# A change to a kernel

A Trainium2 kernel in raw Bass. Each change is traced through the code before it is run; then its result is given, and at the end why.

## The inputs

From the reference program:

~~~python
kernel_name = 'mk_gnn_resnorm_d2_gnn_r16_25a2c8'
~~~

The reference program's inputs, by name, type and shape:

~~~text
x: float32 [3125, 256]
src: int32 [103125]
dst: int32 [103125]
L0_gnn_Wq: float32 [256, 256]
L0_gnn_bq: float32 [256]
L0_gnn_Wk: float32 [256, 256]
L0_gnn_bk: float32 [256]
L0_gnn_Wv: float32 [256, 256]
L0_gnn_bv: float32 [256]
L0_gnn_Wp: float32 [256, 256]
L0_gnn_bp: float32 [256]
L0_gnn_ln_g: float32 [256]
L0_gnn_ln_b: float32 [256]
L0_gnn_W1: float32 [1024, 256]
L0_gnn_b1: float32 [1024]
L0_gnn_W2: float32 [256, 1024]
L0_gnn_b2: float32 [256]
L1_gnn_W_s: float32 [256, 256]
L1_gnn_W_t: float32 [256, 256]
L1_gnn_W_attn: float32 [1, 256]
L1_gnn_W_fc: float32 [256, 256]
L1_gnn_b_fc: float32 [256]
~~~

## The kernel

This version passes the check below. Parts that the changes do not touch are left out, as marked.

~~~python
from contextlib import ExitStack
import numpy as np
import concourse.bass as bass
from concourse import mybir
ALU = mybir.AluOpType
ACT = mybir.ActivationFunctionType
AX = mybir.AxisListType.X
F32 = mybir.dt.float32
BF16 = mybir.dt.bfloat16
I32 = mybir.dt.int32
I16 = mybir.dt.int16
P = 128
N_NODES = 3125
C = 256
H = 8
HD = C // H
FF = 4 * C
KC = C // P
NF = FF // P
E_DRAWN = 50000
N_EDGES = 2 * E_DRAWN + N_NODES
W = -(-N_NODES // P)
# ... lines 23 to 33 left out
FLIGHT = 5
# ... lines 35 to 39 left out
BLOCKS = -(-T // G)
PARTS = 3
# ... lines 42 to 49 left out
NB = 5
ROOM = W * 3 * CW // 2
BATCHES = W // NB
# ... lines 53 to 62 left out
def build(nc, io):
    ctx = ExitStack()
    with ctx:
# ... lines 66 to 71 left out
        def dram(name, shape, dt=F32):
            return nc.dram_tensor(name, shape, dt, kind="Internal").ap()
# ... lines 74 to 94 left out
        wqkv = sb("wqkv", [P, KC, 3 * C])
# ... lines 96 to 100 left out
        bqkv = sb("bqkv", [P, 3 * C])
# ... lines 102 to 146 left out
        stage = slots[:, 0:6 * 2 * C].rearrange("p (j c) -> p j c", j=6)
# ... lines 148 to 171 left out
        xt = tr
# ... lines 173 to 222 left out
        px = psum("px", [P, 6, 512])
# ... lines 224 to 228 left out
        s_const = sem("s_const")
        s_small = sem("s_small")
        s_qkv = sem("s_qkv")
# ... lines 232 to 236 left out
        tab_pe = sem("tab_pe")
        part_out = sem("part_out")
# ... lines 239 to 246 left out
        xt_in = [sem(f"xt_in{s}") for s in range(NB)]
        xt_used = sem("xt_used")
        qkv_out = sem("qkv_out")
        kv_row_ready = sem("kv_row_ready")
        kv_stored = [sem(f"kv_stored{s}") for s in range(NB)]
# ... lines 252 to 273 left out
        xy_in = [sem(f"xy_in{it}") for it in range(BATCHES)]
# ... lines 275 to 298 left out
        sp_seen, act_seen = sem("sp_seen"), sem("act_seen")
        dve_seen = sem("dve_seen")
# ... lines 301 to 319 left out
        QKV = [
# ... lines 321 to 323 left out
        SMALL = [
            (iota[:], io["c_iota"]), (ident[:], io["c_ident"]), (iota_n[:], io["c_iotan"]), (lanes[:], io["c_lanes"]),
            (tcon[:], io["c_tcon"]), (visit, io["c_visit"]), (vtab[:, 2 * VISITS:3 * VISITS], io["c_parity"]),
            (attn[:], io["attn"].partition_broadcast(P)),
        ]
        CONSTS = [
            (wp[:], io["wp"].rearrange("(k p) n -> p k n", p=P)),
            (w1[:], io["w1"].rearrange("(k p) n -> p k n", p=P)),
            (w2[:], io["w2"].rearrange("(k p) n -> p k n", p=P)),
            (wst[:], io["wst"].rearrange("(k p) n -> p k n", p=P)),
            (wfc[:], io["wfc"].rearrange("(k p) n -> p k n", p=P)),
            (bp[:], io["bp"].partition_broadcast(P)),
            (b1[:], io["b1"]), (b2[:], io["b2"].partition_broadcast(P)),
            (bfc[:], io["bfc"].partition_broadcast(P)), (lng[:], io["lng"]), (lnb[:], io["lnb"]),
        ]
        CONST_ALL = 16 * len(CONSTS)
        FIELDS = {"tile": (0, T - 1), "node": (1, N_NODES - WN), "parity": (2, 1)}
        def visit_value(eng, field, v):
            row, top = FIELDS[field]
            return eng.value_load(vtab[0:1, bass.ds(v + row * VISITS, 1)], min_val=0, max_val=top)
        def visit_registers(eng, name, *fields):
            regs = [eng.alloc_register(f"{name}_{field}") for field in fields]
            def fetch(v):
                for field, reg in zip(fields, regs):
                    eng.reg_load(reg, vtab[0:1, bass.ds(v + FIELDS[field][0] * VISITS, 1)])
# ... lines 349 to 383 left out
        EARLY = (PAIRS + 1) // 2
# ... lines 385 to 395 left out
        NP_ORDER = [(name, it) for it in range(BATCHES) for name in ("xy", "xm", "xr", "xrb")]
        for it in range(BATCHES):
            more = it + 1 < BATCHES
# ... lines 399 to 416 left out
        def q_rows(it):
            return wide[:, it % 2 * NB:(it % 2 + 1) * NB, 0:C]
# ... lines 419 to 424 left out
        late = px[:, 5, 0:C]
# ... lines 426 to 430 left out
        free_at, NBLK = kv_at + P, BLOCKS * PARTS
        ones = spare[:, free_at - P:free_at]
        block_rows = spare[0:NBLK, free_at:free_at + PIECE * P].bitcast(I32)
        small_at = free_at + PIECE * P
        block_ends = spare[0:NBLK, small_at:small_at + 2]
        block_diag = spare[0:NBLK, small_at + 2:small_at + 2 + 2 * NBLK].rearrange("p (a k) -> p a k", a=2)
        block_at = small_at + 2 + 2 * NBLK
        block_n = spare[:, block_at:block_at + 2 * BLOCKS].rearrange("p (a k) -> p a k", a=2)
# ... lines 439 to 454 left out
        GRAPH = [(src_i[:], io["src"]), (dst_i[:], io["dst"]), (dst_rows, io["dst_r"].rearrange("(b p) e -> p b e", p=P)),
                 (src_rows, io["src_r"].rearrange("(b p) e -> p b e", p=P)),
                 (block_rows, io["dst_r"][0:BLOCKS * G, :].rearrange("(k t) e -> k (t e)", t=PIECE))]
        GRAPH_ALL = 16 * len(GRAPH)
        TABLES = {"blocks": 24, "linked": 53, "past": 55, "read": 56}
        @block.sync
        def _(sp):
            for dst_ap, src_ap in GRAPH:
                sp.dma_start(dst_ap, src_ap).then_inc(s_graph, 16)
# ... lines 464 to 474 stand in the diff
            sp.dma_start(lo_rows.rearrange("(b p) e -> p b e", p=P), lo_early).then_inc(lo_stored, 16)
            for c in range(THIRDS):
                sp.sem_inc(x_out[c], 1)
            sp.wait_ge(vtab_done, 1)
            total = visit_count(sp)
            def edge_pass(L):
                width = CW if L else C
                all_parts = (L + 1) * (W // NB) * 16 + 1
                def indices(tile, c):
                    sp.dma_start(idx[:, c * S:(c + 1) * S], io["src"][:, bass.ds(tile + c * S, S)]).then_inc(idx_in[L][c], 16)
                def rows(tile, h):
                    sp.dma_start(drow[:, h].rearrange("p j e -> p (j e)"),
                                 dst_short[bass.ds(tile + h * R, R), :].rearrange("j e -> (j e)").partition_broadcast(P)).then_inc(drow_in[L][h], 16)
                def node_parts(node, parity):
                    sp.dma_start(visit_rows[:, bass.ds(parity, 1), 0:width].rearrange("p o c -> p (o c)"),
                                 part_rows[bass.ds(node, P), 0:width]).then_inc(node_in[L], 16)
                def fetched(v, pairs):
                    for p in pairs:
                        landed(sp, L, total, v, p)
                        sp.sem_inc(sp_seen, 1)
                def features_out(v, tile, c):
                    fetched(v, STREAMED[c])
                    sp.wait_ge(x_out[c - 1], v * 16 + (17 if c else 1))
                    sp.sem_inc(sp_seen, 1)
                    sp.dma_start(x_edges[:, bass.ds((tile + c * SPAN) * C, STREAM[c] * C)].rearrange("p (j c) -> p j c", j=STREAM[c]),
                                 proj_kept[c][:, 0:STREAM[c], CW:ROW]).then_inc(x_out[c], 16)
                def products_out(v):
                    node = visit_value(sp, "node", v)
                    sp.wait_ge(wp_act, v * 2 + 3)
                    sp.sem_inc(sp_seen, 1)
                    sp.wait_ge(y_stored, v * 16 + 1)
                    sp.sem_inc(sp_seen, 1)
                    sp.dma_start(y_rows[bass.ds(node, P), :], y_stage).then_inc(y_stored, 16)
# ... lines 508 to 514 left out
                def visit(v, earlier=None):
# ... lines 516 to 518 left out
                    for h in range(HALVES):
                        sp.wait_ge(far[L], v * HALVES + h + 2)
                        sp.sem_inc(sp_seen, 1)
# ... lines 522 to 527 left out
                        if h == 0:
                            sp.wait_ge(expd[L], v * PAIRS + PAIRS)
                            sp.sem_inc(sp_seen, 1)
                            sp.wait_ge(node_in[L], v * 16 + 16)
                            sp.sem_inc(sp_seen, 1)
# ... lines 533 to 537 left out
                def first_parts():
                    sp.wait_ge(part_out, L * (W // NB) * 16 + 17)
                    node_parts(0, 0)
                def run():
                    sp.wait_ge(part_out, all_parts)
                    if L == 0:
                        visit(0)
                        visit(1)
                        with sp.Fori(0, total - 2) as u:
                            visit(sp.snap(u + 2), u)
                        sp.wait_ge(slots_free[0], total * PAIRS + 6)
                        sp.sem_inc(sp_seen, 1)
                        sp.wait_ge(y_stored, most_stored(sp) * 16 + 1)
                        sp.sem_inc(sp_seen, 1)
# ... lines 552 to 556 left out
                        sp.sem_inc(sp_seen, 1)
# ... lines 558 to 561 left out
                    else:
                        with sp.Fori(0, total) as v:
                            visit(v)
                    for c in range(THIRDS):
                        sp.wait_ge(idx_in[L][c], total * 16 + 16)
                        sp.sem_inc(sp_seen, 1)
                    for h in range(HALVES):
                        sp.wait_ge(drow_in[L][h], total * 16 + 16)
                        sp.sem_inc(sp_seen, 1)
                    sp.wait_ge(node_in[L], total * 16 + 16)
                    sp.sem_inc(sp_seen, 1)
                return first_parts, run
            sp.wait_ge(lo_stored, 16)
            sp.wait_ge(short_stored, 16)
            def load_inputs(it):
                sp.dma_start(x_rooms[it], io["x"][it * NB * P:(it + 1) * NB * P, :].rearrange("(w p) c -> p w c", p=P)).then_inc(xy_in[it], 16)
            def load_sums(it):
                sp.dma_start(y_rooms[it], y_rows[it * NB * P:(it + 1) * NB * P, :].rearrange("(w p) c -> p w c", p=P)).then_inc(xy_in[it], 16)
            sp.wait_ge(xt_used, W + 1)
            load_inputs(0)
            sp.wait_ge(tables, 2)
            sp.dma_start(y_rows[N_NODES:NP, :].unsqueeze(0),
                         zeros[:, 0:C].unsqueeze(1).broadcast_to([1, NP - N_NODES, C])).then_inc(y_clear, 16)
            first_parts, first_pass = edge_pass(0)
            first_parts()
            sp.wait_ge(y_clear, 16)
# ... lines 588 to 590 left out
            sp.sem_inc(sp_seen, 1)
            load_sums(BATCHES - 1)
            def store_rows(it):
                for s in range(NB):
                    sp.wait_ge(ndot, it * NB + s + 2)
                    sp.sem_inc(sp_seen, 1)
                    sp.wait_ge(na, NAS["rows", it, s])
                    sp.sem_inc(sp_seen, 1)
                    sp.dma_start(proj_rows[bass.ds(it * (NB * P) + s * P, P), 0:CW], row[:, s]).then_inc(proj_stored, 16)
                    sp.dma_start(narrow_rows[bass.ds(it * (NB * P) + s * P, P), :], row[:, s]).then_inc(proj_stored, 16)
            def store_parts(it):
                sp.dma_start(part_rows[it * NB * P:(it + 1) * NB * P, :].rearrange("(s p) c -> p s c", p=P),
                             target_rows(it)).then_inc(part_out, 16)
            def keep(it):
                sp.wait_ge(nv, NVS["x1", it, NB - 1] + 1)
                sp.sem_inc(sp_seen, 1)
                sp.dma_start(proj_rows[bass.ds(it * (NB * P), NB * P), CW:ROW].rearrange("(s p) c -> p s c", p=P), hn[:]).then_inc(x1_in, 16)
            for it in range(BATCHES - 1):
# ... lines 609 to 617 left out
            sp.wait_ge(part_out, 2 * (W // NB) * 16 + 1)
            for c in range(THIRDS):
                sp.wait_ge(x_out[c], total * 16 + 1)
                sp.sem_inc(sp_seen, 1)
            sp.wait_ge(slots_free[1], total * PAIRS + PAIRS)
            sp.sem_inc(sp_seen, 1)
# ... lines 624 to 626 left out
            def stream(tile, c):
                sp.dma_start(x_streamed[c][:, 0:STREAM[c], :],
                             x_edges[:, bass.ds((tile + c * SPAN) * C, STREAM[c] * C)].rearrange("p (j c) -> p j c", j=STREAM[c])).then_inc(x_in[c], 16)
            def low_rows(tile):
                sp.dma_start(lo_row, lo_rows[bass.ds(tile, LOOKED), :].rearrange("(c j) e -> c (j e)", c=THIRDS)[:, 0:R * P].partition_broadcast(P)).then_inc(lo_in, 16)
            def indices(tile, c):
                at, n = 2 * GATHERED[c][0], 2 * len(GATHERED[c])
                sp.dma_start(idx[:, at:at + n], io["src"][:, bass.ds(tile + at, n)]).then_inc(idx_in[2][c], 16)
            def features(v):
                node = visit_value(sp, "node", v)
                sp.dma_start(x1_rows, proj_rows[bass.ds(node, P), CW:ROW]).then_inc(x1_row_in, 16)
            def output_out(v):
                node = visit_value(sp, "node", v)
                sp.wait_ge(gv, v * GV + GV)
                sp.sem_inc(sp_seen, 1)
                sp.wait_ge(out_stored, v * 16 + 1)
                sp.sem_inc(sp_seen, 1)
                sp.dma_start(io["out"][bass.ds(node, WN), :], out_stage[0:WN, :]).then_inc(out_stored, 16)
# ... lines 645 to 662 left out
            def visit(v, earlier=None):
                fetch(v + 1)
                after, = value()
                for c in range(THIRDS):
                    for p in GATHERED[c]:
                        sp.wait_ge(gathered_x[p], v * 32 + 32)
                        sp.sem_inc(sp_seen, 1)
# ... lines 670 to 672 left out
                    sp.sem_inc(sp_seen, 1)
# ... lines 674 to 677 left out
                sp.sem_inc(sp_seen, 1)
# ... lines 679 to 683 left out
            with sp.Fori(0, total - 2) as u:
# ... lines 685 to 688 left out
            sp.sem_inc(sp_seen, 1)
            for c in range(THIRDS):
                sp.wait_ge(x_in[c], total * 16)
                sp.sem_inc(sp_seen, 1)
            for c in (0, 1):
                sp.wait_ge(idx_in[2][c], total * 16)
                sp.sem_inc(sp_seen, 1)
            output_out(last_visit(sp))
            sp.wait_ge(out_stored, total * 16 + 1)
            sp.sem_inc(sp_seen, 1)
        @block.gpsimd
        def _(pool):
            pool.wait_ge(tables, 9)
            pool.partition_all_reduce(span_all[:].rearrange("p a w -> p (a w)"),
                                      span[:].rearrange("p a w -> p (a w)"), P,
                                      bass.bass_isa.ReduceOp.max).then_inc(span_red, 1)
            pool.wait_ge(vtab_done, 1)
            total = visit_count(pool)
            def gather_pair(L, p, out, rows, done):
                for i in (0, 1):
                    pool.indirect_dma_start(
                        out=out[:, i, :], out_offset=None, in_=rows,
                        in_offset=bass.IndirectOffsetOnAxis(ap=idx[:, 2 * p + i:2 * p + i + 1], axis=0)).then_inc(done, 16)
# ... lines 712 to 714 left out
            def gathers_kv():
                with pool.Fori(0, total) as v:
# ... lines 717 to 721 left out
            def gathers_proj():
                with pool.Fori(0, total) as v:
# ... lines 724 to 730 left out
            def gathers_x():
                with pool.Fori(0, total) as v:
# ... lines 733 to 737 left out
            for s in range(NB):
                pool.wait_ge(kv_stored[s], 16 * (W // NB) + 1)
            gathers_kv()
            pool.wait_ge(s_const, CONST_ALL)
            pool.sem_inc(npl, 1)
            for it in range(BATCHES):
# ... lines 744 to 760 left out
            pool.partition_all_reduce(rng_all[:], rng[:], P, bass.bass_isa.ReduceOp.max).then_inc(ep, 1)
# ... lines 762 to 764 left out
            with pool.If_ne(slow, 0):
                pool.wait_ge(slow_max, 1)
                pool.partition_all_reduce(node_max_all, node_max, P, bass.bass_isa.ReduceOp.max).then_inc(slow_all, 1)
                pool.wait_ge(slow_max, 2)
                pool.partition_all_reduce(node_max_all, node_max, P, bass.bass_isa.ReduceOp.add).then_inc(slow_all, 1)
            pool.wait_ge(feat_stored, 16 * NB)
# ... lines 771 to 778 stand in the diff
            pe.wait_ge(tables, TABLES["past"])
            pe.matmul(pa[:, 0:LOW], ones[0:W - 1, :], past[0:W - 1, 0:LOW], start=True, stop=True)
# ... lines 781 to 798 stand in the diff
            total = visit_count(pe)
            def expand(L, width, parity, v, p):
                if p == 0:
# ... lines 802 to 808 left out
                for i in (0, 1):
                    into = px[:, p % FLIGHT, i * C:i * C + width] if L == 0 else px[:, 2 * (p % RING) + i, 0:width]
                    mm = pe.matmul(into, hots_t[:, 2 * p + i, :], flat(visit_rows[:, bass.ds(parity, 1), 0:width]), start=True, stop=True)
                mm.then_inc(expd[L], 1)
            def sum_pair(v, p, earlier):
# ... lines 814 to 819 left out
                into = pa if p < EARLY else px[:, FLIGHT]
                for i, j in enumerate(flight(p)):
                    mm = pe.matmul(into[:, 0:C + H], onehot[:, j, :], sums_in[:, 2 * (p % FLIGHT) + i, :], start=(p % EARLY == 0 and i == 0), stop=True,
                                   skip_group_check=True)
                mm.then_inc(summed, 1)
# ... lines 825 to 827 left out
            def sums_transposed(v):
                pe.wait_ge(nd, v * ND + NDS["agg"])
                pe.wait_ge(wp_act, v * 2 + 1)
                for c in range(KC):
                    mm = pe.transpose(pn[:, c * P:(c + 1) * P], normed[:, c * P:(c + 1) * P], ident[:])
                mm.then_inc(wp_pe, 1)
            def sums_projected(v):
                pe.wait_ge(wp_act, v * 2 + 2)
                for c in range(KC):
                    mm = pe.matmul(pn[:, C:2 * C], tr[:, 0, c, :], wp[:, c, :], start=(c == 0), stop=(c == KC - 1))
                mm.then_inc(wp_pe, 1)
# ... lines 839 to 862 left out
            with pe.Fori(0, total - 2) as u:
# ... lines 864 to 867 left out
            def transposed(bank, rows_s):
                for c in range(KC):
                    mm = pe.transpose(bank[:, c * P:(c + 1) * P], rows_s[:, c * P:(c + 1) * P], ident[:])
                mm.then_inc(nt, 1)
# ... lines 872 to 877 left out
            def mlp_in(it, s):
# ... lines 879 to 883 left out
                for f in range(NF):
                    for c in range(KC):
                        mm = pe.matmul(px[:, 2 * (s % 2) + f // 4, (f % 4) * P:(f % 4 + 1) * P], w1[:, c, f * P:(f + 1) * P],
                                       hT[:, s, c, :], start=(c == 0), stop=(c == KC - 1))
                mm.then_inc(nt, 1)
            def mlp_out(it, s):
# ... lines 890 to 894 left out
                for f in range(NF):
                    mm = pe.matmul(px[:, 4 + s % 2, 0:C], hid[:, s % 2, f, :], w2[:, f, :], start=(f == 0), stop=(f == NF - 1))
                mm.then_inc(nt, 1)
            def x1_transposed(it):
                for s in range(NB):
# ... lines 900 to 902 left out
                    elif it + 1 < BATCHES:
                        pe.wait_ge(na, NAS["hT", it + 1, 3 + s])
                    transposed(tbank[(s + 1) % 2], hn[:, s])
            def projected(it):
                for s in range(NB):
                    pe.wait_ge(na, NAS["x1T", it, s])
                    for c in range(KC):
                        mm = pe.matmul(px[:, s, :], tr[:, s, c, :], wst[:, c, :], start=(c == 0), stop=(c == KC - 1))
                    mm.then_inc(nt, 1)
# ... lines 912 to 914 left out
            for it in range(BATCHES):
# ... lines 916 to 920 left out
                if it + 1 < BATCHES:
# ... lines 922 to 924 left out
            def denominators(v, g):
                if g == 0:
                    pe.wait_ge(dv, v + 1)
                for j in range(g * R, (g + 1) * R):
                    mm = pe.matmul(pn[:, 0:3 * W], lo_hot[:, :, j], hi_ex[:, :, :, j].rearrange("p a n -> p (a n)"),
                                   start=False, stop=True, skip_group_check=True)
                mm.then_inc(dpe, 1)
# ... lines 932 to 951 left out
            with pe.Fori(0, total - 2) as u:
# ... lines 953 to 955 left out
            def sum_rows(v, p):
# ... lines 957 to 962 left out
                for i in (0, 1):
                    mm = pe.matmul(into, weights[:, 2 * p + i, :], x_slots(p)[:, i, :], start=(i == 0 and p % EARLY == 0), stop=True,
                                   skip_group_check=True)
                mm.then_inc(slots_free[2], 1)
            def look(v):
                pe.wait_ge(low_hot, v + 1)
                for c in range(THIRDS):
                    for j in range(R):
                        mm = pe.matmul(px[:, c, j * 3 * W:(j + 1) * 3 * W], lo_t[:, c, j, :], recip3.rearrange("p a w -> p (a w)"), start=True, stop=True)
                mm.then_inc(looked, 1)
# ... lines 973 to 975 left out
            def out_transposed(w):
                pe.wait_ge(gv, w * GV + GVS["agg"])
                for c in range(KC):
                    mm = pe.transpose(pn[:, c * P:(c + 1) * P], agg[:, c * P:(c + 1) * P], ident[:])
                mm.then_inc(gt, 1)
            def out_projected(w):
                pe.wait_ge(ga, w * GA + GAS["aggT"])
                for c in range(KC):
                    mm = pe.matmul(pn[:, C:2 * C], tr[:, 0, c, :], wfc[:, c, :], start=(c == 0), stop=(c == KC - 1))
                mm.then_inc(gt, 1)
# ... lines 986 to 1003 left out
            with pe.Fori(0, total - 1) as u:
                sums(pe.snap(u + 1), u)
            out_transposed(last_visit(pe))
            out_projected(last_visit(pe))
        @block.scalar
# ... lines 1009 to 1016 stand in the diff
            for it in range(BATCHES):
                for s in range(NB):
                    act.wait_ge(kv_row_ready, it * NB + s + 1)
# ... lines 1020 to 1025 stand in the diff
            total = visit_count(act)
            for L in (0, 1):
                act.sem_inc(far[L], 1)
                act.sem_inc(hot_t[L], 1)
            act.sem_inc(hot[0], RING)
            def node_distances(L, v, h):
# ... lines 1032 to 1034 left out
                act.activation(hots_t[:, half(h), :], drow[:, h], ACT.Abs, bias=nn_tab[:, bass.ds(v, 1)]).then_inc(far[L], 1)
# ... lines 1036 to 1038 left out
            def edge_distances(t0, v, p):
                act.wait_ge(hot[0], v * PAIRS + p + 1)
                act.sem_inc(act_seen, 1)
                for i, j in enumerate(flight(p)):
                    ins = act.activation(away[:, j, :], iota_w[:], ACT.Abs, bias=ndst_f[:, bass.ds(t0 + (2 * p + i), 1)])
# ... lines 1044 to 1052 left out
            def window_nodes(v, earlier=None):
# ... lines 1054 to 1056 left out
                act.activation(iota_w[:], iota_n[:], ACT.Identity, bias=n_tab[:, bass.ds(v, 1)]).then_inc(iotaw_set, 1)
                act.wait_ge(iotaw_set, 1 if earlier is None else earlier + 2)
            def sums_copied(v):
                act.wait_ge(wp_pe, v * 2 + 1)
                act.copy(tr[:, 0], pn[:, 0:C].rearrange("p (k n) -> p k n", k=KC)).then_inc(wp_act, 1)
# ... lines 1062 to 1101 left out
            with act.Fori(0, total - 2) as u:
# ... lines 1103 to 1116 left out
            def h_copied(it, s):
                after_pe("hT", it, s)
                for c in range(KC):
# ... lines 1120 to 1123 left out
            for it in range(BATCHES):
                more = it + 1 < BATCHES
                for s in range(NB):
# ... lines 1127 to 1129 left out
                    for f in range(NF):
                        ins = act.activation(hid[:, s % 2, f, :], px[:, 2 * (s % 2) + f // 4, (f % 4) * P:(f % 4 + 1) * P], ACT.Gelu, bias=b1[:, f:f + 1])
# ... lines 1132 to 1141 left out
                for s in range(NB):
                    after_pe("x1T", it, s)
                    act.copy(tr[:, s], tbank[(s + 1) % 2][:, 0:C].rearrange("p (k n) -> p k n", k=KC)).then_inc(na, 1)
                for s in range(NB):
                    after_pe("proj", it, s)
                    act.wait_ge(proj_stored, it * (32 * NB) + 1)
                    act.copy(row[:, s, 0:C], px[:, s, 0:C])
                    if it >= 2 and s == 0:
                        act.wait_ge(part_out, (BATCHES + it - 1) * 16 + 1)
                    act.copy(target_rows(it)[:, s, 0:C], px[:, s, C:2 * C]).then_inc(na, 1)
# ... lines 1152 to 1162 left out
            with act.Fori(0, total - 1) as u:
# ... lines 1164 to 1168 left out
            with act.Fori(0, total) as v:
                act.wait_ge(gt, v * GT + GTS["aggT"])
                act.copy(tr[:, 0], pn[:, 0:C].rearrange("p (k n) -> p k n", k=KC)).then_inc(ga, 1)
# ... lines 1172 to 1174 left out
        def _(dve):
            dve.sem_inc(qkv_out, 1)
            dve.memset(eps[:], EPS).then_inc(tables, 1)
            dve.memset(zeros[:], 0.0).then_inc(tables, 1)
            dve.memset(ones, 1.0)
            dve.memset(ones_row[:], 1.0)
            dve.memset(floor[:], -CLIP)
# ... lines 1182 to 1187 stand in the diff
            dve.tensor_reduce(tile_hi[:], dst_rows, AX, ALU.max).then_inc(tables, 1)
            dve.wait_ge(tables, 4)
            lo_b = tile_lo[:].unsqueeze(1).broadcast_to([P, W, TB])
            hi_b = tile_hi[:].unsqueeze(1).broadcast_to([P, W, TB])
# ... lines 1192 to 1194 left out
            dve.tensor_tensor(hit[:], hit2[:, 0], hit2[:, 1], ALU.mult).then_inc(tables, 1)
            dve.wait_ge(tables, 7)
            dve.tensor_tensor(hit2[:], hit[:].unsqueeze(1).broadcast_to([P, 2, W, TB]), tcon[:, 2:4], ALU.mult).then_inc(tables, 1)
            dve.wait_ge(tables, 8)
# ... lines 1199 to 1210 stand in the diff
            dve.memset(dots[:], 0.0).then_inc(tables, 1)
            dve.tensor_copy(src_hib[:], src_hi[:]).then_inc(tables, 1)
            dve.tensor_copy(iota_b[:], iota[:]).then_inc(tables, 1)
            n = 20
            def link(ins):
                nonlocal n
# ... lines 1217 to 1230 stand in the diff
            link(dve.tensor_tensor(excess[:, BLOCKS:2 * BLOCKS - 1], block_n[:, 0, 1:BLOCKS], block_n[:, 0, 0:BLOCKS - 1], ALU.subtract))
            link(dve.tensor_tensor(excess[:, 2 * BLOCKS:3 * BLOCKS - 1], block_n[:, 0, 0:BLOCKS - 1], block_n[:, 0, 1:BLOCKS], ALU.subtract))
            link(dve.tensor_scalar(excess[:, 2 * BLOCKS - 1:2 * BLOCKS], block_n[:, 0, 0:1], float(WN - 1), None, ALU.add))
            link(dve.tensor_scalar(excess[:, 3 * BLOCKS - 1:3 * BLOCKS], block_n[:, 0, BLOCKS - 1:BLOCKS], -1.0, float(N_NODES - WN), ALU.mult, ALU.add))
            link(dve.tensor_scalar(excess[:, 0:2 * BLOCKS], excess[:, 0:2 * BLOCKS], -float(WN - 1), None, ALU.add))
# ... lines 1236 to 1241 stand in the diff
            link(dve.tensor_scalar(wf[:, 0], wf[:, 0], float(T - 1), None, ALU.min))
            link(dve.tensor_tensor(wf[:, 1], end, wf[:, 0], ALU.subtract))
            link(dve.tensor_scalar(wf[:, 1], wf[:, 1], float(G - 1), float(G), ALU.add, ALU.max))
# ... lines 1245 to 1255 left out
            link(dve.tensor_tensor(wf[:, 3, 0:W - 1], wf[:, 3, 0:W - 1], wf[:, 0, 1:W], ALU.add))
            assert n == TABLES["linked"], n
            dve.wait_ge(tab_pe, 2)
# ... lines 1259 to 1264 stand in the diff
            dve.scalar_tensor_tensor(out=past[0:1, LOW:VISITS], in0=visit[0:1, LOW:VISITS], scalar=float(G), in1=px[0:1, 1, 0:VISITS - LOW],
# ... lines 1266 to 1271 stand in the diff
            link(dve.tensor_tensor(past[0:1, 0:BLOCKS], past[0:1, 0:BLOCKS], excess[0:1, 0:BLOCKS], ALU.add))
            dve.tensor_copy(vtab[:, VISITS:2 * VISITS], n_tab[0:1, :])
# ... lines 1274 to 1296 stand in the diff
            dve.scalar_tensor_tensor(out=moved[:, 1:VISITS], in0=n_tab[:, 0:VISITS - 1], scalar=lanes[:, 0:1], in1=n_tab[:, 1:VISITS],
                                     op0=ALU.add, op1=ALU.subtract).then_inc(moved_set, 1)
            dve.wait_ge(moved_set, 1)
# ... lines 1300 to 1312 left out
            def products(v, p):
                dve.wait_ge(expd[0], v * PAIRS + p + 1 + PAIRS)
                landed(dve, 0, total, v, p)
                dve.tensor_tensor(prod[:, p % 3].rearrange("p (j c) -> p j c", j=2), px[:, p % FLIGHT, :].rearrange("p (j c) -> p j c", j=2),
                                  kv_pairs[p][:, :, 0:C], ALU.mult).then_inc(mul1, 1)
            def scores(v, p):
                dve.wait_ge(mul1, v * PAIRS + p + 1 + FLIGHT)
                dve.tensor_reduce(score[:, p % FLIGHT], prod[:, p % 3].rearrange("p (j h d) -> p j h d", j=2, h=H), AX, ALU.add).then_inc(red1, 1)
# ... lines 1321 to 1333 left out
            def finish(v, step):
                if step == "acc":
                    dve.wait_ge(opened, v + 2)
                    dve.wait_ge(summed, v * PAIRS + PAIRS + FLIGHT)
                    dve.tensor_tensor(agg[:], agg[:], px[:, FLIGHT, 0:C + H], ALU.add).then_inc(nd, 1)
                    dve.tensor_scalar(shift_hot[:], iota[:], moved[:, bass.ds(v + 1, 1)], None, ALU.is_equal).then_inc(nd, 1)
# ... lines 1340 to 1373 left out
            with dve.Fori(0, total - 2) as u:
# ... lines 1375 to 1379 left out
            def first_statistics(it):
# ... lines 1381 to 1383 left out
                for s in range(NB):
                    dve.wait_ge(nv, NVS["st0", it, s] + 1)
                    dve.sem_inc(dve_seen, 1)
# ... lines 1387 to 1398 left out
            def sums_out_of(it, s):
                dve.wait_ge(nt, NTS["mlp", it, s])
                dve.tensor_tensor(xs[:, s], px[:, 4 + s % 2, 0:C], x_rooms[it][:, s], ALU.add).then_inc(nv, 1)
            for it in range(BATCHES):
                more = it + 1 < BATCHES
# ... lines 1404 to 1415 left out
                for s in range(NB):
                    dve.wait_ge(nv, NVS["st1", it, s] + 1)
                    dve.sem_inc(dve_seen, 1)
# ... lines 1419 to 1422 left out
                if it == 0:
                    dve.wait_ge(y_stored, total * 16 + 1)
                    dve.sem_inc(dve_seen, 1)
# ... lines 1426 to 1430 left out
                if it >= 2:
                    dve.wait_ge(part_out, (BATCHES + it - 1) * 16 + 1)
# ... lines 1433 to 1442 left out
            dve.wait_ge(part_out, 2 * (W // NB) * 16 + 1)
# ... lines 1444 to 1446 left out
            def weighed(v, step):
                def done(name):
                    dve.wait_ge(dsplit, v * len(DS) + DS[name])
                if step == "high":
                    t0 = visit_value(dve, "tile", v)
                    dve.tensor_tensor(hi_hot, iota_j, src_hib[:, bass.ds(t0, G)].unsqueeze(1).broadcast_to([P, W, G]), ALU.is_equal).then_inc(dh, 1)
# ... lines 1453 to 1478 left out
            def scored(v, earlier=None, second=False):
# ... lines 1480 to 1495 left out
                for p in range(PAIRS):
# ... lines 1497 to 1499 left out
                    if second and p == 0:
                        dve.wait_ge(shift_pe, 1)
                        dve.tensor_reduce(top[0:1, 1:2], pa[0:1, 0:P], AX, ALU.max).then_inc(shift_set, 1)
# ... lines 1503 to 1516 left out
                if earlier is None:
                    dve.tensor_reduce(top[:, 0:1], dots[:, 2], AX, ALU.max).then_inc(shift_set, 1)
# ... lines 1519 to 1521 left out
                dve.sem_inc(dve_seen, 1)
# ... lines 1523 to 1526 left out
            dve.sem_inc(dve_seen, 1)
            with dve.Fori(0, total - 2) as u:
                scored(dve.snap(u + 2), dve.snap(u + 1))
            for c in range(THIRDS):
                dve.wait_ge(x_out[c], total * 16 + 1)
                dve.sem_inc(dve_seen, 1)
# ... lines 1533 to 1536 left out
            dve.tensor_reduce(rng[:, 0:1], e_all[:, 0:T], AX, ALU.max).then_inc(ev, 1)
            dve.tensor_reduce(dots[:, 0, 0:1], e_all[:, 0:T], AX, ALU.min).then_inc(sv, 1)
# ... lines 1539 to 1541 left out
            dve.sem_inc(dve_seen, 1)
            dve.tensor_reduce(dsum[:], pn[:, 0:3 * W].rearrange("p (a w) -> p w a", a=3), AX, ALU.add).then_inc(fv, 1)
# ... lines 1544 to 1554 left out
            with dve.If_ne(slow, 0):
                dve.memset(count, 0.0).then_inc(sv, 1)
                dve.memset(m_edge, 0.0).then_inc(sv, 1)
                with dve.Fori(0, NP) as node:
# ... lines 1559 to 1563 left out
                    dve.tensor_reduce(node_max[:, bass.ds(node, 1)], masked, AX, ALU.max).then_inc(sv, 1)
# ... lines 1565 to 1570 left out
                with dve.Fori(0, NP) as node:
                    dve.wait_ge(sv, node * 3 + NP * 4 + 5)
                    dve.tensor_scalar(pen, src_f[:, 0:T], count, node_max_all[:, bass.ds(node, 1)], ALU.is_equal, ALU.mult).then_inc(sv, 1)
# ... lines 1574 to 1584 left out
                with dve.Fori(0, NP) as node:
# ... lines 1586 to 1590 left out
                    dve.tensor_reduce(node_max[:, bass.ds(node, 1)], masked, AX, ALU.add).then_inc(sv, 1)
# ... lines 1592 to 1599 left out
                dve.tensor_reduce(dsum[:], by_lane, AX, ALU.add).then_inc(sv, 1)
# ... lines 1601 to 1631 left out
            def reciprocals(v):
                dve.wait_ge(hi_set, v + 1)
                dve.sem_inc(dve_seen, 1)
                dve.wait_ge(looked, v + 1)
                dve.tensor_tensor(px[:, 0:THIRDS, 0:R * 3 * W], px[:, 0:THIRDS, 0:R * 3 * W], hi_g, ALU.mult).then_inc(picked, 1)
                dve.wait_ge(picked, v + 1)
                dve.tensor_reduce(found, px[:, 0:THIRDS, 0:R * 3 * W].rearrange("p c (j n) -> p c j n", j=R), AX, ALU.add).then_inc(found_set, 1)
# ... lines 1639 to 1643 left out
            def output(v):
# ... lines 1645 to 1649 left out
                dve.sem_inc(dve_seen, 1)
# ... lines 1651 to 1655 left out
                dve.sem_inc(dve_seen, 1)
# ... lines 1657 to 1660 left out
                dve.sem_inc(dve_seen, 1)
                dve.wait_ge(out_stored, v * 16 + 1)
                dve.tensor_scalar(out_stage, sums_out, mv[:, 0, 0:1], rstd[:, 1, 0:1], ALU.subtract, ALU.mult).then_inc(gv, 1)
            def sums(v, earlier=None):
# ... lines 1665 to 1667 left out
                dve.tensor_scalar(shift_hot[:], iota[:], moved[:, bass.ds(v, 1)], None, ALU.is_equal).then_inc(dgs, 1)
                dve.tensor_scalar(dst_g[:], ndst_f[:, bass.ds(t0, G)], -1.0, n_tab[:, bass.ds(v, 1)], ALU.mult, ALU.subtract).then_inc(dgs, 1)
# ... lines 1670 to 1727 left out
def kernel(x, src, dst, L0_gnn_Wq, L0_gnn_bq, L0_gnn_Wk, L0_gnn_bk, L0_gnn_Wv, L0_gnn_bv, L0_gnn_Wp, L0_gnn_bp,
# ... lines 1729 to 1755 left out
    io = {k: nc.dram_tensor(f"in_{k}", arrays[f"in_{k}"].shape, mybir.dt.from_np(arrays[f"in_{k}"].dtype), kind="ExternalInput").ap()
          for k in INPUTS}
    io["out"] = nc.dram_tensor("out", (N_NODES, C), F32, kind="ExternalOutput").ap()
    build(nc, io)
    return run_bass_kernel_spmd(nc, [arrays], core_ids=[0]).results[0]["out"]
~~~

## The check

Each version is built for the chip and then run in the instruction-level simulator with its race detector on. The run must end, and the outputs must be finite and agree with the reference within bounds. A version can fail by a data race, a semaphore race, a deadlock, NaN or inf, wrong values, a read of memory that it has not written, or a refusal by the build. The simulator fills memory that was never written with NaN and refuses most reads of bytes that still belong to an earlier tile.

## Change 1, to the kernel above

~~~diff
--- before.py
+++ after.py
@@ -464,11 +464,11 @@
             for dst_ap, src_ap in SMALL:
                 sp.dma_start(dst_ap, src_ap).then_inc(s_small, 16)
             sp.sem_inc(xt_used, 1)
-            with sp.Fori(0, W // NB) as it:
-                sp.wait_ge(xt_used, it * NB + 1)
-                sp.sem_inc(sp_seen, 1)
+            with sp.Fori(0, W // NB - 1) as it:
                 for s in range(NB):
-                    sp.dma_start(xt[:, s], io["xt"][bass.ds(it * NB + s, 1)].rearrange("o p k n -> p (o k) n")).then_inc(xt_in[s], 16)
+                    sp.wait_ge(xt_used, it * NB + s + 2)
+                    sp.sem_inc(sp_seen, 1)
+                    sp.dma_start(xt[:, s], io["xt"][bass.ds((it + 1) * NB + s, 1)].rearrange("o p k n -> p (o k) n")).then_inc(xt_in[s], 16)
             sp.wait_ge(short_set, 1)
             sp.dma_start(dst_short.rearrange("(b p) e -> p b e", p=P), short_early).then_inc(short_stored, 16)
             sp.wait_ge(lo_set, 2)
@@ -771,8 +771,22 @@
             gathers_x()
         @block.tensor
         def _(pe):
+            pe.wait_ge(s_qkv, 16 * len(QKV))
+            def qkv_tiles(first, end):
+                for i in range(first, end):
+                    pe.wait_ge(xt_in[i % NB], i // NB * 16 + 16)
+                    if i >= 2:
+                        pe.wait_ge(qkv_out, 2 * (i - 1) + 1)
+                    b = 2 + 2 * (i % 2)
+                    for k in range(KC):
+                        pe.matmul(px[:, b, :], xt[:, i % NB, k, :], wqkv[:, k, 0:2 * C], start=(k == 0), stop=(k == KC - 1))
+                    for k in range(KC):
+                        mm = pe.matmul(px[:, b + 1, 0:C], xt[:, i % NB, k, :], wqkv[:, k, 2 * C:3 * C], start=(k == 0), stop=(k == KC - 1))
+                    mm.then_inc(xt_used, 1)
+            qkv_tiles(0, 4)
             pe.wait_ge(tables, TABLES["blocks"])
-            pe.matmul(px[:, 2, 0:2 * NBLK], ones[0:NBLK, :], block_diag.rearrange("p a k -> p (a k)"), start=True, stop=True).then_inc(tab_pe, 1)
+            pe.matmul(px[:, 1, 0:2 * NBLK], ones[0:NBLK, :], block_diag.rearrange("p a k -> p (a k)"), start=True, stop=True).then_inc(tab_pe, 1)
+            qkv_tiles(4, 6)
             pe.wait_ge(tables, TABLES["linked"])
             pe.matmul(pn[0:W - 1, 0:1], wf[0:1, 2, 0:W - 1], ones[0:1, 0:1], start=True, stop=True)
             pe.matmul(pn[0:W - 1, 1:2], wf[0:1, 3, 0:W - 1], ones[0:1, 0:1], start=True, stop=True).then_inc(tab_pe, 1)
@@ -781,18 +795,8 @@
             pe.matmul(pn[:, 2 * LOW - VISITS:LOW], ones[0:W - 1, :], past[0:W - 1, LOW:VISITS], start=True, stop=True)
             pe.matmul(px[0:1, 0, 0:LOW], cols[0:W - 1, 1:2], past[0:W - 1, 0:LOW], start=True, stop=True)
             pe.matmul(px[0:1, 1, 0:VISITS - LOW], cols[0:W - 1, 1:2], past[0:W - 1, LOW:VISITS], start=True, stop=True).then_inc(tab_pe, 1)
+            qkv_tiles(6, W)
             pe.wait_ge(tables, TABLES["read"])
-            pe.wait_ge(s_qkv, 16 * len(QKV))
-            with pe.Fori(0, W // NB) as it:
-                for s in range(NB):
-                    pe.wait_ge(xt_in[s], it * 16 + 16)
-                    pe.wait_ge(qkv_out, it * (2 * NB) + (2 * (s - 2) if s >= 3 else 0) + 1)
-                    b = 2 * (s % 3)
-                    for k in range(KC):
-                        pe.matmul(px[:, b, :], xt[:, s, k, :], wqkv[:, k, 0:2 * C], start=(k == 0), stop=(k == KC - 1))
-                    for k in range(KC):
-                        mm = pe.matmul(px[:, b + 1, 0:C], xt[:, s, k, :], wqkv[:, k, 2 * C:3 * C], start=(k == 0), stop=(k == KC - 1))
-                    mm.then_inc(xt_used, 1)
             pe.wait_ge(s_small, 16 * len(SMALL))
             pe.wait_ge(s_const, CONST_ALL)
             pe.wait_ge(vtab_done, 1)
@@ -1009,8 +1013,8 @@
         def _(act):
             for dst_ap, src_ap in QKV:
                 act.dma_start(dst_ap, src_ap).then_inc(s_qkv, 16)
-            for dst_ap, src_ap in CONSTS:
-                act.dma_start(dst_ap, src_ap).then_inc(s_const, 16)
+            for s in range(NB):
+                act.dma_start(xt[:, s], io["xt"][s:s + 1].rearrange("o p k n -> p (o k) n")).then_inc(xt_in[s], 16)
             for s in range(NB):
                 act.sem_inc(kv_stored[s], 1)
             act.sem_inc(part_out, 1)
@@ -1020,6 +1024,9 @@
                     act.dma_start(kv_rows[it * NB * P + s * P:it * NB * P + (s + 1) * P, :], stage[:, s, :]).then_inc(kv_stored[s], 16)
                 act.wait_ge(qkv_out, (it + 1) * (2 * NB) + 1)
                 act.dma_start(part_rows[it * NB * P:(it + 1) * NB * P, 0:C].rearrange("(s p) c -> p s c", p=P), q_rows(it)).then_inc(part_out, 16)
+                if it == 0:
+                    for dst_ap, src_ap in CONSTS:
+                        act.dma_start(dst_ap, src_ap).then_inc(s_const, 16)
             act.wait_ge(s_small, 16 * len(SMALL))
             act.wait_ge(s_const, CONST_ALL)
             act.wait_ge(vtab_done, 1)
@@ -1182,6 +1189,18 @@
             for i, n in enumerate((1, 2, W - EARLIEST, W - SETTLED)):
                 dve.memset(before_end[:, i:i + 1], float(n))
             dve.memset(agg[:], 0.0)
+            def qkv_rows(first, end):
+                for i in range(first, end):
+                    it, s, b = i // NB, i % NB, 2 + 2 * (i % 2)
+                    dve.wait_ge(xt_used, i + 2)
+                    dve.sem_inc(dve_seen, 1)
+                    dve.wait_ge(kv_stored[s], it * 16 + 1)
+                    dve.tensor_tensor(stage[:, s, :], px[:, b, :], bqkv[:, 0:2 * C], ALU.add).then_inc(kv_row_ready, 1)
+                    if it >= 2 and s == 0:
+                        dve.wait_ge(part_out, (it - 1) * 16 + 1)
+                    dve.wait_ge(kv_row_ready, i + 1)
+                    dve.sem_inc(qkv_out, 1)
+                    dve.tensor_tensor(q_rows(it)[:, s], px[:, b + 1, 0:C], bqkv[:, 2 * C:3 * C], ALU.add).then_inc(qkv_out, 1)
             dve.wait_ge(s_graph, GRAPH_ALL)
             dve.wait_ge(s_small, 16 * len(SMALL))
             dve.tensor_reduce(tile_lo[:], dst_rows, AX, ALU.min).then_inc(tables, 1)
@@ -1199,12 +1218,15 @@
             dve.tensor_reduce(span[:], hit2[:], AX, ALU.max).then_inc(tables, 1)
             dve.tensor_scalar(ndst_f[:], dst_i[:], -1.0, None, ALU.mult).then_inc(tables, 1)
             dve.tensor_copy(src_f[:], src_i[:]).then_inc(tables, 1)
+            dve.wait_ge(s_qkv, 16 * len(QKV))
+            qkv_rows(0, 1)
             dve.wait_ge(tables, 10)
             dve.tensor_scalar(dst_i[:], src_i[:], 7, None, ALU.arith_shift_right).then_inc(tables, 1)
             dve.wait_ge(tables, 12)
             dve.tensor_copy(src_hi[:], dst_i[:]).then_inc(tables, 1)
             dve.wait_ge(tables, 13)
             dve.scalar_tensor_tensor(out=src_lob[:], in0=src_hi[:], scalar=float(-P), in1=src_f[:], op0=ALU.mult, op1=ALU.add).then_inc(tables, 1)
+            qkv_rows(1, 2)
             dve.tensor_scalar(attn_lo[:], attn[:], SLOPE, None, ALU.mult).then_inc(tables, 1)
             dve.tensor_scalar(attn_hi[:], attn[:], 1.0 - SLOPE, None, ALU.mult).then_inc(tables, 1)
             dve.memset(e_all[:], 0.0).then_inc(tables, 1)
@@ -1217,14 +1239,16 @@
                 n += 1
                 ins.then_inc(tables, 1)
                 dve.wait_ge(tables, n)
+            qkv_rows(2, 3)
             link(dve.tensor_reduce(block_ends[:, 0:1], block_rows, AX, ALU.min))
             link(dve.tensor_reduce(block_ends[:, 1:2], block_rows, AX, ALU.max))
+            qkv_rows(3, 4)
             link(dve.tensor_scalar(block_diag[:, 0], ident[0:NBLK, 0:NBLK], block_ends[:, 0:1], None, ALU.mult))
             link(dve.tensor_scalar(block_diag[:, 1], ident[0:NBLK, 0:NBLK], block_ends[:, 1:2], None, ALU.mult))
             assert n == TABLES["blocks"]
             dve.wait_ge(tab_pe, 1)
-            link(dve.tensor_reduce(block_n[:, 0], px[:, 2, 0:NBLK].rearrange("p (k t) -> p k t", t=PARTS), AX, ALU.min))
-            link(dve.tensor_reduce(block_n[:, 1], px[:, 2, NBLK:2 * NBLK].rearrange("p (k t) -> p k t", t=PARTS), AX, ALU.max))
+            link(dve.tensor_reduce(block_n[:, 0], px[:, 1, 0:NBLK].rearrange("p (k t) -> p k t", t=PARTS), AX, ALU.min))
+            link(dve.tensor_reduce(block_n[:, 1], px[:, 1, NBLK:2 * NBLK].rearrange("p (k t) -> p k t", t=PARTS), AX, ALU.max))
             link(dve.tensor_scalar(block_n[:, 0], block_n[:, 0], float(N_NODES - WN), None, ALU.min))
             link(dve.tensor_scalar(block_n[:, 1], block_n[:, 1], float(N_NODES - 1), None, ALU.min))
             link(dve.tensor_tensor(excess[:, 0:BLOCKS], block_n[:, 1], block_n[:, 0], ALU.subtract))
@@ -1236,6 +1260,7 @@
             link(dve.tensor_reduce(worst, excess, AX, ALU.max))
             link(dve.tensor_scalar(by_block[:, 0:1], worst, 0.0, None, ALU.is_le))
             link(dve.tensor_scalar(by_block[:, 1:2], by_block[:, 0:1], -1.0, 1.0, ALU.mult, ALU.add))
+            qkv_rows(4, 5)
             dve.wait_ge(span_red, 1)
             end, start = span_all[0:1, 0, :], span_all[0:1, 1, :]
             link(dve.tensor_scalar(wf[:, 0], start, -1.0, float(TPAD), ALU.mult, ALU.add))
@@ -1259,6 +1284,7 @@
             link(dve.tensor_copy(cols[0:W - 1, :], pn[0:W - 1, 0:2]))
             link(dve.tensor_scalar(past[0:W - 1], visit[0:W - 1], cols[0:W - 1, 0:1], None, ALU.is_ge))
             assert n == TABLES["past"], n
+            qkv_rows(5, 6)
             dve.wait_ge(tab_pe, 3)
             dve.tensor_scalar(n_tab[:, 0:LOW], pa[:, 0:LOW], by_block[:, 1:2], float(WN), ALU.mult, ALU.mult)
             dve.scalar_tensor_tensor(out=past[0:1, 0:LOW], in0=visit[0:1, 0:LOW], scalar=float(G), in1=px[0:1, 0, 0:LOW], op0=ALU.mult, op1=ALU.add)
@@ -1266,6 +1292,7 @@
                                      op0=ALU.mult, op1=ALU.add)
             link(dve.tensor_scalar(n_tab[:, LOW:VISITS], pn[:, 2 * LOW - VISITS:LOW], by_block[:, 1:2], float(WN), ALU.mult, ALU.mult))
             link(dve.scalar_tensor_tensor(out=n_tab[:, 0:BLOCKS], in0=block_n[:, 0], scalar=by_block[:, 0:1], in1=n_tab[:, 0:BLOCKS], op0=ALU.mult, op1=ALU.add))
+            qkv_rows(6, 7)
             link(dve.tensor_scalar(past[0:1, :], past[0:1, :], wf[:, 0, 0:1], float(T - 1), ALU.add, ALU.min))
             link(dve.tensor_scalar(past[0:1, :], past[0:1, :], by_block[0:1, 1:2], None, ALU.mult))
             link(dve.tensor_scalar(excess[0:1, 0:BLOCKS], visit[0:1, 0:BLOCKS], by_block[0:1, 0:1], float(G), ALU.mult, ALU.mult))
@@ -1274,23 +1301,12 @@
             dve.tensor_scalar(nn_tab[:], n_tab[:], -1.0, lanes[:, 1:2], ALU.mult, ALU.add)
             link(dve.tensor_copy(vtab[:, 0:VISITS], past[0:1, :]))
             dve.sem_inc(vtab_done, 1)
+            qkv_rows(7, 8)
             dve.tensor_copy(short_early, dst_rows).then_inc(short_set, 1)
             dve.tensor_scalar(src_rows, src_rows, P - 1, None, ALU.bitwise_and).then_inc(lo_set, 1)
             dve.wait_ge(lo_set, 1)
             dve.tensor_copy(lo_early, src_rows).then_inc(lo_set, 1)
-            dve.wait_ge(s_qkv, 16 * len(QKV))
-            for it in range(BATCHES):
-                for s in range(NB):
-                    b = 2 * (s % 3)
-                    dve.wait_ge(xt_used, it * NB + s + 2)
-                    dve.sem_inc(dve_seen, 1)
-                    dve.wait_ge(kv_stored[s], it * 16 + 1)
-                    dve.tensor_tensor(stage[:, s, :], px[:, b, :], bqkv[:, 0:2 * C], ALU.add).then_inc(kv_row_ready, 1)
-                    if it >= 2 and s == 0:
-                        dve.wait_ge(part_out, (it - 1) * 16 + 1)
-                    dve.wait_ge(kv_row_ready, it * NB + s + 1)
-                    dve.sem_inc(qkv_out, 1)
-                    dve.tensor_tensor(q_rows(it)[:, s], px[:, b + 1, 0:C], bqkv[:, 2 * C:3 * C], ALU.add).then_inc(qkv_out, 1)
+            qkv_rows(8, W)
             dve.wait_ge(qkv_out, 2 * W + 1)
             dve.sem_inc(dve_seen, 1)
             dve.wait_ge(part_out, BATCHES * 16 + 1)
~~~

### Trace

1. Hunks in order.
- SP: the `xt` loop now covers tiles 5 to 24, one wait per tile on `xt_used`, incrementing `xt_in[s]`; `sp.sem_inc(xt_used, 1)` stays above it.
- PE: QKV matmuls are unrolled as `qkv_tiles` over px banks 2 to 5 and split around the table matmuls. The block table moves from px bank 2 to bank 1.
- PE, end: `qkv_tiles(6, W)` precedes the `read` wait; the old loop on banks 0 to 5 goes.
- ACT: the first five `xt` loads move to its queue; CONSTS move after the first `kv_rows`/`part_rows` batch.
- DVE: `qkv_rows` is defined early and split into 0, 1, ..., 7, then 8 to 24; the `block_n` reads move to bank 1; the old loop goes.

2. Constants: W = ceil(3125/128) = 25, NB = 5, BATCHES = 5. The SP loop runs it = 0..3. First trip, s = 0: wait 2, load tile 5 into slot 0. Middle, it = 2, s = 2: wait 14, load tile 17. Last, it = 3, s = 4: wait 21, load tile 24. With one seed, value 21 means 20 tiles multiplied, so tile 19 has left slot 4. The counts fit.

3. Does `xt_in[s]` mix two queues? ACT's DMA brings 16. SP's next one into slot s waits for tile s, and PE's tile s waited `xt_in[s]` at 16. The two DMAs of a slot are therefore never in flight together, and the 16-per-DMA arithmetic holds. PE tile 24 waits 24//5*16+16 = 80, five DMAs.

4. PSUM reuse. Tile i uses b = 2 + 2*(i%2), so tile i reuses the banks of i-2. `pe.wait_ge(qkv_out, 2 * (i - 1) + 1)`: tile 2 waits 3 = seed 1 plus row 0's two increments; tile 24 waits 47 = 1 + 2*23, rows 0 to 22. Could row i-1's early `sem_inc` stand in for row i-2's last increment? Before that `sem_inc`, DVE waits `kv_row_ready` at i, set when stage row i-1 completes, after row i-2's q add on the strict FIFO. The count is sound, and both engines never hold one bank.

5. Table banks. Block sums go to bank 1 and are read after `tab_pe` 1; the next write of bank 1 follows `tables` "past", which follows those linked reads. Banks 0 and 1, pa and pn are read after `tab_pe` 3; tiles 6 to 24 touch only banks 2 to 5, and PE still waits "read" before leaving setup. No bank collision appears.

6. Is there a cycle? PE runs tiles 0 to 3 before "blocks"; tiles 2 and 3 need rows 0 and 1. DVE runs rows 0 to 3 before reaching `tables` 24; row 3 needs tile 3. PE then makes `tab_pe` 1 and tiles 4 and 5, needing rows 2 and 3, both past. Row 4 needs tile 4, row 5 needs tile 5, both issued before "linked". Tiles 6 and 7 need rows 4 and 5; rows 6 and 7 come later. SP's loads need only PE's progress. Stage slots need `kv_stored`, which ACT supplies from `kv_row_ready`. No cycle.

7. First reads. `wqkv` and `bqkv` are covered by PE's and DVE's `s_qkv` waits; `xt` by `xt_in`. CONSTS load later, but PE, ACT and Pool still wait `CONST_ALL`. Rows are now written into `stage` (in `slots`) and `wide` while table data is alive. Whether `dst_rows`, `src_rows` or `hit2` lie in `slots` or `wide` is in lines left out, so nothing rests on that.

8. Removed order: who orders the seed of `xt_used`? Formerly PE's first increment followed `xt_in[s]`, set by an SP DMA issued after `sp.sem_inc(xt_used, 1)`. Every PE increment thus came after the seed, and `xt_used` at i+2 meant exactly the seed plus tiles 0 to i.

9. Now tiles 0 to 4 come from ACT's queue. PE's path to its first `mm.then_inc(xt_used, 1)` is `s_qkv` (ACT), `xt_in[0]` (ACT), and matmuls. No SP event after the seed lies on it. Tile 1 needs only `xt_in[1]`, with no `qkv_out` wait since i < 2. So PE can post two increments with the seed still pending.

10. Does another wait restore the order? DVE's row 0 follows `s_graph` and `s_small`, whose DMAs SP issues before the seed; their completion does not say the later `sem_inc` has run. Tile 5's load is after the seed, but tiles 0 to 4 have already incremented. Hence DVE's `dve.wait_ge(xt_used, 2)` for row 0 can be met by seed + tile 0, or by tile 0 + tile 1. Two unordered engines increment this semaphore, and the wait asks for less than all pending increments.

11. Does it damage data? With the seed late, value 2 means tiles 0 and 1 finished, which is stricter. So no memory race follows; the fault lies in the semaphore alone. SP's own waits follow its seed and are not ambiguous. In time SP issues 13 DMAs before the seed, while PE waits on DMA round trips, so the seed usually lands first, but no line makes it so. Other printed seeds such as `qkv_out` and `kv_stored` come from the engine that later increments or issues the DMA.

12. Weighing: bank, slot and deadlock counts close. The one open place is the seed of `xt_used`, whose link to PE went with the moved first loads. A detector that demands ordered increments would name it at row 0's wait; one that looks only at memory accesses would pass it, since the values stay conservative. The hidden aliasing of `wide` and `slots` is a lesser risk. The forecast is a semaphore race on `xt_used`, with moderate confidence.

Verdict before the run: it fails with a semaphore race (chance of passing: 39 in 100).

### Result

The version failed with a semaphore race.

~~~text
SemaphoreRace: DVE (I-6829) waits for semaphore $123 xt_used >= 2, which can be met by SP (I-65) (incremented it to 1), PE (I-2195) (incremented it to 2) and also by PE (I-2195) (incremented it to 2), PE (I-2200) (incremented it to 3): on hardware the wait may pass after either.
~~~

## Trying a fix

Steps 8 to 10 found this: SP (I-65) is the seed of `xt_used`, PE (I-2195) and PE (I-2200) are tiles 0 and 1, and DVE (I-6829) is row 0's wait for 2. The seed can be put ahead of PE's increments: ACT can post it before its first loads.

~~~diff
--- before.py
+++ after.py
@@ -464,5 +464,4 @@
             for dst_ap, src_ap in SMALL:
                 sp.dma_start(dst_ap, src_ap).then_inc(s_small, 16)
-            sp.sem_inc(xt_used, 1)
             with sp.Fori(0, W // NB - 1) as it:
                 for s in range(NB):
@@ -1012,4 +1011,5 @@
         @block.scalar
         def _(act):
+            act.sem_inc(xt_used, 1)
             for dst_ap, src_ap in QKV:
                 act.dma_start(dst_ap, src_ap).then_inc(s_qkv, 16)
~~~

PE's first increment follows its waits on `s_qkv` and `xt_in[0]`, both raised by DMAs that ACT now issues after the seed. Value i + 2 again means the seed and tiles 0 to i, so every count on `xt_used` stands, SP's included. No new wait, and the seed is ACT's first instruction, behind no wait, so no new cycle. The risk left is a fault the first one hid, above all table data sharing `slots` or `wide` with the early rows, which left-out lines decide. Chance of passing: 77 in 100.

The patched version passed the check.

The run confirms that a seed on ACT's queue, ahead of the loads PE waits for, satisfies the detector; the patched version was not run on a chip. The patch cures the fault and takes back no part of the change: the early loads and split rows stay, and the price is one `sem_inc` ahead of ACT's first DMA. The feared clash of table data with early rows did not show in this run.

## Why change 1 failed

The rule, which the check's message applies: a wait for a count races when an increment it did not count is ordered neither after the wait nor after the increments that it counted, and the wait can also be met by it in place of one that it counted.

Before the change SP issued every `xt` load after its seed, and PE waited for that load; this ordered them.

By the code only the checker objects: a late seed makes DVE wait for one tile more. The Trainium skill's TensorE page has matmuls complete in program order.

The trace in hindsight. The forecast was right. Steps 8 to 10 decided it, and they hold. Recounted: 13 DMAs before the seed (5 in GRAPH, 8 in SMALL), 47 for tile 24's `qkv_out` wait, 80 for its `xt_in` wait, and 21 for the last wait of SP's `xt` loop all hold. The result settles step 12's doubt whether the detector objects to unordered increments that stay conservative: it does. Step 7's aliasing of `slots` and `wide` rested on left-out lines; the patched version keeps those early writes and passes the check.

To carry over. When a change moves first loads to another queue, check whether a semaphore's seed was ordered before the consumer's increments only through those loads. If so, a wait that counts both and does not itself follow the seed can be met without the seed, unless the consumer has no further increment or its next increment is ordered after that wait or after the seed.
